# A change to a kernel

A Trainium2 kernel in raw Bass. Each change is traced through the code before it is run; then its result is given, and at the end why.

## The reference

~~~python
import numpy as np
import jax
import jax.numpy as jnp
def _softmax(x, axis=-1):
    return jax.nn.softmax(x, axis=axis)
def _gelu(x):
    return jax.nn.gelu(x, approximate=True)
def _silu(x):
    return jax.nn.silu(x)
def _sigmoid(x):
    return jax.nn.sigmoid(x)
def _layernorm(x, axis=-1, eps=1e-05):
    m = jnp.mean(x, axis=axis, keepdims=True)
    v = jnp.var(x, axis=axis, keepdims=True)
    return (x - m) / jnp.sqrt(v + eps)
def _scatter_add(tgt, idx, src, axis=0):
    return tgt.at[idx].add(src)
def _segment_sum(src, seg, n):
    return jax.ops.segment_sum(src, seg, n)
kernel_name = 'mk_adj_preln_d1_adj_r2_f6f162'
def setup_inputs(seed: int=0):
    np.random.seed(seed)
    _w = jnp.asarray
    def _rec_inputs():
        import jax
        import jax.numpy as jnp
        _gk = jax.random.key(seed)
        x = 7.22e-05 + 1 * jax.random.normal(jax.random.fold_in(_gk, 1), (1354, 512), jnp.float32)
        _a = jax.random.bernoulli(jax.random.fold_in(_gk, 2), 0.00295421, (1354, 1354))
        _a = jnp.logical_or(_a, jnp.swapaxes(_a, -1, -2))
        _a = jnp.logical_or(_a, jnp.eye(1354, dtype=bool))
        _af = _a.astype(jnp.float32)
        _d = jnp.maximum(_af.sum(-1), 1.0) ** (-0.5)
        _af = _af * _d[..., :, None] * _d[..., None, :]
        adj = _af
        return (x, adj)
    x, adj = _rec_inputs()
    def _L0_gnn_setup():
        import jax, jax.numpy as jnp
        import numpy as np
        N = 4096
        D = 512
        def adjacent_mat(adj):
            adj = adj + jnp.eye(adj.shape[0], dtype=adj.dtype)
            deg = jnp.sum(adj, axis=1)
            dinv = jnp.where(deg > 0, deg ** (-0.5), 0.0).astype(adj.dtype)
            return dinv[:, None] * adj * dinv[None, :]
        key = jax.random.key(seed)
        k1, k2 = jax.random.split(key)
        x = jax.random.normal(k1, (N, D), dtype=jnp.float32)
        Coefficient2 = 1e-08 * jnp.ones((N, N), dtype=jnp.float32)
        A = jax.random.uniform(k2, (N, N), dtype=jnp.float32)
        return {'x': x, 'Coefficient2': Coefficient2, 'A': A}
    _L0_gnn_all = _L0_gnn_setup()
    _L0_gnn_in = {k: v for k, v in _L0_gnn_all.items() if k in ()}
    del _L0_gnn_all
    return {'x': x, 'adj': adj}
def reference(x, adj):
    import jax
    import jax.numpy as jnp
    def _L0_gnn_ref(x, Coefficient2, A):
        import jax, jax.numpy as jnp
        import numpy as np
        N = 4096
        D = 512
        def adjacent_mat(adj):
            adj = adj + jnp.eye(adj.shape[0], dtype=adj.dtype)
            deg = jnp.sum(adj, axis=1)
            dinv = jnp.where(deg > 0, deg ** (-0.5), 0.0).astype(adj.dtype)
            return dinv[:, None] * adj * dinv[None, :]
        A_c = jax.lax.stop_gradient(A)
        adj = adjacent_mat((A_c + A_c.T) * 0.5)
        y = Coefficient2 @ adj
        y = y @ x
        return y
    h = jnp.maximum(_layernorm(x, axis=-1), 0.0)
    x = x + _L0_gnn_ref(h, adj, adj)
    return x
_drawn_inputs = setup_inputs
def setup_inputs(seed=0):
    import zlib
    import numpy as np
    out = dict(_drawn_inputs(seed))
    spreads = {}
    factors = {}
    for name, (base, spread) in spreads.items():
        noise = np.random.default_rng([zlib.crc32(name.encode()), seed]).standard_normal(out[name].shape)
        drawn = base * np.exp(spread * noise) if base else spread * noise
        out[name] = jnp.asarray(drawn.astype(out[name].dtype))
    for name, factor in factors.items():
        out[name] = (out[name] * factor).astype(out[name].dtype)
    return out
~~~

## The kernel

This version passes the check below. Parts that the changes do not touch are left out, as marked.

~~~python
import concourse.bass as bass
from concourse import mybir
from contextlib import ExitStack
P = 128
def graph_layer(nc: bass.Bass, x: bass.AP, A: bass.AP, AT_in: bass.AP, x_t: bass.AP, out_t: bass.AP):
    f32 = mybir.dt.float32
    f32r = mybir.dt.float32r
    ALU = mybir.AluOpType
    ACT = mybir.ActivationFunctionType
    D, N = out_t.shape
    NB = -(-N // P)
    FULL = NB - 1
    TAIL = N - FULL * P
    DUP = P - TAIL
    MIX = 3 * TAIL - P
    YROWS = A.shape[0] - NB * P
    X, Y = FULL, NB
    LO = 8
    LOC = LO * P
    HIC = N - LOC
    SECOND = [*range(LO, NB - 2), NB - 1, NB - 2]
    DB = D // P
    PIECE = 512
    PER_SLOT = 3
    HB = FULL // 2
    HALF = D // 2
    M1, M2 = slice(0, PIECE), slice(PIECE, 2 * PIECE)
    CLASSIC = 0
    P1 = CLASSIC + NB
    P2 = P1 + HB
    P6 = P2 + HB
    TAIL_11 = P6 + HB
    P7 = TAIL_11 + 1
    TAIL_2 = P7 + HB
    P4 = TAIL_2 + 1
    P5 = P4 + HB
    TAIL_12 = P5 + HB
    P3 = TAIL_12 + 1
    NPIECES = P3 + HB
    BLOCK_ORDER = ((0, 1), (2,), (3, 4))
    REST_EARLY = 3 * P
    AROWS = 6
    XBUFS = 3
    SLOTS = 3
    WARM = (14, 4, 3, 2)
    BY_KIND = 6
    TAIL_SHIFT = 16
    EPS = 1e-5
    TINY = 1.1754943508222875e-38
    FIRST_CUTS = ((0, 5 * P), (5 * P, LOC), (LOC, N))
    def rows_of(b):
        return YROWS if b == Y else P
    def cols_of(i):
        return TAIL if i == NB - 1 else P
    ctx = ExitStack()
    with ctx:
        def sb(name, shape, dt):
            return ctx.enter_context(nc.sbuf_tensor(name, shape, dt))
        def sem(name):
            return ctx.enter_context(nc.semaphore(name))
        def next_offset():
            return -(-nc.sbuf_base // 32) * 32
        def at(name, shape, dt, offset):
            return nc.alloc_sbuf_tensor_at(name, shape, dt, offset=offset)
        z_at = next_offset()
        sb("zone_z", [P, NB * 2 * D], f32)
        g_at = next_offset()
        sb("zone_g", [P, NB * 2 * D], f32)
        S = at("S", [P, AROWS, N], f32, z_at)
        x_at = z_at + -(-AROWS * N * 4 // 32) * 32
        x_in = at("x_in", [P, XBUFS, D], f32, x_at)
        xr = at("xr", [P, XBUFS, D], f32, x_at + XBUFS * D * 4)
        z = at("z", [P, NB, 2, D], f32r, z_at)
        g = at("g", [P, NB, 2, D], f32r, g_at)
        x_res = at("x_res", [P, DB, N], f32, g_at)
        t_even = at("t_even", [P, 2, HB, HALF], f32r, g_at + DB * N * 4)
        t_odd = at("t_odd", [P, 2, HB, HALF], f32r, g_at + (DB * N + 2 * HB * HALF) * 4)
        AT = sb("AT", [P, NB + 1, N], f32)
        S_hi_at = next_offset()
        sb("zone_S_hi", [P, (NB + 1) * HIC], f32)
        S_hi = at("S_hi", [P, NB + 1, HIC], f32, S_hi_at)
        t13 = sb("t13", [P, 2, HB, HALF], f32)
        t24 = at("t24", [P, 2, HB, HALF], f32, S_hi_at)
        p1_copy = sb("p1_copy", [P, 2, PIECE], f32)
# ... lines 85 to 105 left out
        bank = [ctx.enter_context(nc.psum_tensor(f"bank{b}", [P, D], f32)) for b in range(8)]
# ... lines 107 to 114 left out
        out_done = sem("out_done")
# ... lines 116 to 147 left out
        bank_done = sem("bank_done")
        z_head = sem("z_head")
        drained = sem("drained")
        piece_used = sem("piece_used")
        classic_done = sem("classic_done")
        p1_done = sem("p1_done")
        p6_done = sem("p6_done")
        c11_done = sem("c11_done")
        p7_done = sem("p7_done")
        c21_done = sem("c21_done")
        p5_done = sem("p5_done")
        c12_done = sem("c12_done")
        p1_copied = sem("p1_copied")
        p1_added = sem("p1_added")
        p6_added = sem("p6_added")
        p7_added = sem("p7_added")
        result = sem("result")
# ... lines 165 to 169 left out
        z_copied = sem("z_copied")
        t1_made = sem("t1_made")
# ... lines 172 to 176 left out
        C_SECOND = FULL + 1
        C_THIRD = C_SECOND + len(SECOND)
        PIECES = PER_SLOT * SLOTS
        LAST_OF = {P1 - 1: (classic_done, DB), P2 - 1: (p1_done, 2), P7 - 2: (p6_done, 2), TAIL_11: (c11_done, 2),
                   TAIL_2 - 1: (p7_done, 2), P5 - 1: (c21_done, 2), TAIL_12 - 1: (p5_done, 2)}
        def wait_slot(engine, c):
            before = c - SLOTS
            if before == FULL:
                engine.wait_ge(bank_done, LO)
            elif before >= 0:
                engine.wait_ge(chunk_used, before + 1 if before < FULL else before)
        def column(c):
            i = SECOND[c - C_SECOND]
            return (i - LO) * P, cols_of(i), TAIL_SHIFT if i == NB - 1 else 0
        def piece(q):
            slot = (C_SECOND + q // PER_SLOT) % SLOTS
            at_col = q % PER_SLOT * 2 * PIECE
            both = ring.rearrange("p s t c -> p s (t c)")[:, slot, at_col:at_col + 2 * PIECE]
            return both.rearrange("p (t c) -> p t c", t=2)
        def wait_piece_free(engine, q):
            before = q - PIECES
            if before < 0:
                engine.wait_ge(chunk_used, C_SECOND + q // PER_SLOT)
            elif before in LAST_OF:
                engine.wait_ge(*LAST_OF[before])
            else:
                engine.wait_ge(piece_used, before + 1 - sum(last < before for last in LAST_OF))
        block = ctx.enter_context(nc.Block())
        @block.sync
        def _(sp):
            def fetch_x(b):
                r = rows_of(b)
                if b >= XBUFS:
                    sp.wait_ge(xr_ready, b - XBUFS + 1)
                sp.dma_start(x_in[0:r, b % XBUFS, :], x[b * P:b * P + r, :]).then_inc(load_x[b], 16)
            def fetch_second_row():
                sp.dma_start(S[:, 1, 0:LOC], A[P:2 * P, 0:LOC]).then_inc(load_row[0], 16)
                sp.dma_start(AT[:, 1, 0:LOC], AT_in[P:2 * P, 0:LOC]).then_inc(load_turned_row[0], 16)
                sp.dma_start(S[:, 1, LOC:N], A[P:2 * P, LOC:N]).then_inc(load_second_hi, 16)
                sp.dma_start(AT[:, 1, LOC:N], AT_in[P:2 * P, LOC:N]).then_inc(load_second_hi, 16)
            fetch_x(0)
            for j, (c0, c1) in enumerate(FIRST_CUTS):
                sp.dma_start(AT[:, 0, c0:c1], AT_in[0:P, c0:c1]).then_inc(load_first_turned[j], 16)
            for b in range(1, NB + 1):
                r = rows_of(b)
                fetch_x(b)
                if b >= AROWS:
                    sp.wait_ge(rests, b - AROWS + 1)
                if b == 1:
                    fetch_second_row()
                    continue
                sp.dma_start(S[0:r, b % AROWS, :], A[b * P:b * P + r, :]).then_inc(load_row[b - 1], 16)
                sp.dma_start(AT[0:r, b, :], AT_in[b * P:b * P + r, :]).then_inc(load_turned_row[b - 1], 16)
            sp.wait_ge(drained, LO + SECOND.index(NB - 1) + 1)
            sp.dma_start(z[TAIL:P, X, 0, :].bitcast(f32), rest_tail[0:DUP, :].bitcast(f32)).then_inc(tail_z_done, 16)
            sp.dma_start(z[TAIL:MIX, X, 1, :].bitcast(f32),
                         rest_tail[DUP:TAIL, :].bitcast(f32)).then_inc(tail_z_done, 16)
            sp.wait_ge(chunk_used, C_THIRD - 1)
            sp.dma_start(x_res[:, :, :], x_t.rearrange("(j p) n -> p j n", p=P)).then_inc(res_done, 16)
            def store(count, j, cols):
                sp.wait_ge(result, count)
                sp.dma_start(out_t[j * P:(j + 1) * P, cols], x_res[:, j, cols]).then_inc(out_done, 16)
            for j in range(DB):
                store(j + 1, j, slice(LOC, N))
            store(DB + 1, 0, M1)
            store(DB + 2, 1, M1)
            store(DB + 3, 0, M2)
            store(DB + 4, 1, M2)
            store(DB + 5, 2, M2)
            store(DB + 6, 3, M2)
            store(DB + 7, 2, M1)
            store(DB + 8, 3, M1)
            sp.wait_ge(out_done, (DB + 8) * 16)
        @block.gpsimd
        def _(pool):
            nc.gpsimd.memset(eye2[:], 0.0).then_inc(zeroed, 1)
            nc.gpsimd.memset(neg_half[:], -0.5)
            pool.wait_ge(zeroed, 1)
            nc.gpsimd.affine_select(out=eye2[:], in_=eye2[:], compare_op=ALU.not_equal, fill=2.0, base=0,
# ... lines 256 to 277 left out
            def powers(b):
                r = rows_of(b)
                pool.wait_ge(squares_ready, b + 1)
                nc.gpsimd.tensor_scalar(base[0:r, b, 0:1], squares[0:r, b:b + 1], 1.0 / D, EPS,
                                        ALU.mult, ALU.add).then_inc(var_ready, 1)
                pool.wait_ge(var_ready, b + 1)
                pool.wait_ge(degree_ready, b + 1)
                nc.gpsimd.tensor_tensor(power[0:r, b, :], base[0:r, b, :], neg_half[0:r, :],
                                        ALU.pow).then_inc(power_ready, 1)
# ... lines 287 to 318 left out
        def _(act):
            def x_moments(b):
                r = rows_of(b)
                if b >= XBUFS:
                    act.wait_ge(g_ready, b - XBUFS + 1)
                act.wait_ge(load_x[b], 16)
                nc.scalar.activation(xr[0:r, b % XBUFS, :], x_in[0:r, b % XBUFS, :], ACT.Copy,
                                     accum_out=x_sum[0:r, b:b + 1]).then_inc(x_summed, 1)
                act.wait_ge(x_summed, b + 1)
                nc.scalar.mul(minus_mean[0:r, b:b + 1], x_sum[0:r, b:b + 1], -1.0 / D).then_inc(mean_ready, 1)
# ... lines 329 to 337 left out
            def head_first_row():
                act.wait_ge(first_summed, 1)
                c1 = FIRST_CUTS[0][1]
                nc.scalar.copy(ring[:, 0, 0, 0:c1], S[:, 0, 0:c1]).then_inc(first_head, 1)
                act.wait_ge(row_summed, 1)
                nc.scalar.copy(ring[:, 0, 0, c1:LOC], S[:, 0, c1:LOC]).then_inc(heads, 1)
            def head_row(k):
                wait_slot(act, k)
                act.wait_ge(row_summed, 2 * k + 1)
                nc.scalar.copy(ring[:, k % SLOTS, 0, 0:LOC], S[:, k % AROWS, 0:LOC]).then_inc(heads, 1)
            def scale_g(b):
                r = rows_of(b)
                act.wait_ge(scale_ready, b + 1)
                act.wait_ge(xr_ready, b + 1)
                w = HALF if b == 1 else D
                nc.scalar.activation(g[0:r, min(b, FULL), b - min(b, FULL), 0:w], xr[0:r, b % XBUFS, 0:w], ACT.Copy,
                                     scale=g_scale[0:r, b:b + 1]).then_inc(g_head, 1)
            def head_column(c):
                c0, cols, shift = column(c)
                wait_slot(act, c)
                v = ring[:, c % SLOTS, 0, shift:shift + NB * P].rearrange("p (k c) -> p k c", c=P)
                nc.scalar.copy(v[:, :, 0:cols], S_hi[:, 0:NB, c0:c0 + cols]).then_inc(heads, 1)
            def head_piece(q, k, cols):
                wait_piece_free(act, q)
                nc.scalar.copy(piece(q)[:, 0, 0:cols.stop - cols.start], AT[:, k, cols]).then_inc(heads, 1)
            def head_classic(k):
                head_piece(CLASSIC + k, k, slice(LOC, N))
            def head_p1(k):
                head_piece(P1 + k, k, M1)
            def head_p2(k):
                head_piece(P2 + k, HB + k, M1)
            def head_p6(k):
                act.wait_ge(s2_made, k + 1)
                head_piece(P6 + k, k, M1)
            def head_p7(k):
                act.wait_ge(s3_made, k + 1)
                head_piece(P7 + k, k, M1)
            def head_p4(k):
                head_piece(P4 + k, HB + k, M2)
            def head_p5(k):
                act.wait_ge(s1_made, k + 1)
                head_piece(P5 + k, k, M2)
            def head_p3(k):
                act.wait_ge(s4_made, k + 1)
                head_piece(P3 + k, HB + k, M1)
            def copy_z(i, src):
                nc.scalar.activation(t13[:, :, i, :], src.rearrange("p (h c) -> p h c", h=2), ACT.Copy,
                                     scale=d_scale[:, i:i + 1]).then_inc(z_copied, 1)
            def head_t(dst, source):
                nc.scalar.copy(dst[:, 0], source).then_inc(t_head, 1)
            def copy_p1():
                for j in range(2):
                    act.wait_ge(p1_done, j + 1)
                    nc.scalar.copy(p1_copy[:, j, :], bank[j][:, :]).then_inc(p1_copied, 1)
            def z_evac(i, src):
                r = cols_of(i)
                for part in (0,) if i < FULL else (0, 1):
                    nc.scalar.activation(z[0:r, i, part, :], src[0:r, :], ACT.Copy,
                                         scale=d_scale[0:r, i:i + 1]).then_inc(z_head, 1)
            for j, (c0, c1) in enumerate(FIRST_CUTS):
                act.dma_start(S[:, 0, c0:c1], A[0:P, c0:c1]).then_inc(load_first[j], 16)
# ... lines 399 to 417 left out
            act.wait_ge(row_summed, 2 * NB + 2)
            head_column(C_SECOND)
            head_column(C_SECOND + 1)
            act.wait_ge(rests, FULL + 1)
            act.wait_ge(g_ready, NB + 1)
            act.wait_ge(d_ready, NB)
            for i in range(LO):
                act.wait_ge(bank_done, i + 1)
                if i < HB:
                    copy_z(i, bank[i])
                z_evac(i, bank[i])
            head_column(C_SECOND + 2)
            for s, i in enumerate(SECOND):
                act.wait_ge(chunk_used, C_SECOND + s)
                z_evac(i, bank[s])
                for k in range(s * PER_SLOT, (s + 1) * PER_SLOT):
# ... lines 434 to 440 left out
            head_t(t_even, t24[:, 0])
            head_p1(HB - 1)
            for k in range(HB):
                head_p2(k)
            act.wait_ge(t3_made, HB)
            head_t(t_odd, t13[:, 1])
            for k in range(HB - 1):
                head_p6(k)
            copy_p1()
            head_p6(HB - 1)
            head_piece(TAIL_11, X, M1)
            for k in range(HB):
                head_p7(k)
            head_piece(TAIL_2, X, M2)
            head_p4(0)
            head_p4(1)
# ... lines 457 to 463 left out
            head_p5(2)
            act.wait_ge(p7_done, 2)
            head_t(t_odd, t13[:, 0])
            head_p5(3)
# ... lines 468 to 473 left out
        def _(dve):
            def add_first_rows():
# ... lines 476 to 479 left out
                for j, signal in enumerate((first_summed, row_summed)):
# ... lines 481 to 483 left out
                    nc.vector.scalar_tensor_tensor(out=S[:, 0, c0:c1], in0=S[:, 0, c0:c1], scalar=1.0,
                                                   in1=AT[:, 0, c0:c1], op0=ALU.mult, op1=ALU.add,
                                                   accum_out=first_sums[:, j:j + 1]).then_inc(signal, 1)
                dve.wait_ge(first_summed, 1)
                dve.wait_ge(row_summed, 1)
# ... lines 489 to 516 left out
            def scales(b):
                r = rows_of(b)
                dve.wait_ge(power_ready, b + 1)
                dve.wait_ge(positive_ready, b + 1)
                nc.vector.tensor_scalar(g_scale[0:r, b:b + 1], power[0:r, b, 1:2], positive[0:r, b:b + 1],
                                        power[0:r, b, 0:1], ALU.mult, ALU.mult).then_inc(scale_ready, 1)
            def first_g_factor():
                dve.wait_ge(first_rstd_ready, 1)
                dve.wait_ge(positive_ready, 1)
                nc.vector.tensor_tensor(first_factor[:, :], power[:, 0, 0:1], positive[:, 0:1],
                                        ALU.mult).then_inc(first_factor_ready, 1)
            def head_of_first_g():
                dve.wait_ge(xr_ready, 1)
                dve.wait_ge(first_factor_ready, 1)
                dve.wait_ge(power_ready, 1)
                nc.vector.tensor_scalar(g[:, 0, 0, :], xr[:, 0, :], power[:, 0, 1:2], first_factor[:, :],
                                        ALU.mult, ALU.mult).then_inc(g_head, 1)
            def right_of_second_g():
                dve.wait_ge(xr_ready, 2)
                dve.wait_ge(scale_ready, 2)
                nc.vector.tensor_scalar(g[:, 1, 0, HALF:D], xr[:, 1, HALF:D], g_scale[:, 1:2], None,
                                        ALU.mult).then_inc(second_g_right, 1)
            def rest_first_row(c0, c1, signal):
                nc.vector.tensor_tensor(ring[:, 0, 1, c0:c1], S[:, 0, c0:c1], ring[:, 0, 0, c0:c1].bitcast(f32),
                                        ALU.subtract).then_inc(signal, 1)
            def z_scale(b):
                nc.vector.tensor_tensor(d_scale[:, b:b + 1], power[:, b, 1:2], positive[:, b:b + 1],
                                        ALU.mult).then_inc(d_ready, 1)
            def rest_row(k):
                dve.wait_ge(heads, k + 1)
                nc.vector.tensor_tensor(ring[:, k % SLOTS, 1, 0:LOC], S[:, k % AROWS, 0:LOC],
                                        ring[:, k % SLOTS, 0, 0:LOC].bitcast(f32), ALU.subtract).then_inc(rests, 1)
            def mixed_tail(dst, head, source):
                return nc.vector.scalar_tensor_tensor(out=dst, in0=head, scalar=minus_rests[0:MIX, :], in1=source,
                                                      op0=ALU.mult, op1=ALU.add)
            def rest_tail_row():
                dve.wait_ge(heads, X + 1)
                dve.wait_ge(masks_ready, 3)
                mixed_tail(ring[0:MIX, X % SLOTS, 1, 0:LOC], ring[0:MIX, X % SLOTS, 0, 0:LOC].bitcast(f32),
                           S[0:MIX, Y % AROWS, 0:LOC]).then_inc(rests, 1)
            def rest_g(b):
                dve.wait_ge(g_head, b + 1)
                if b == 0:
                    dve.wait_ge(scale_ready, 1)
                if b == 1:
                    dve.wait_ge(second_g_right, 1)
                nc.vector.scalar_tensor_tensor(out=g[:, b, 1, :], in0=xr[:, b % XBUFS, :],
                                               scalar=g_scale[:, b:b + 1], in1=g[:, b, 0, :].bitcast(f32),
                                               op0=ALU.mult, op1=ALU.subtract).then_inc(g_ready, 1)
            def tail_g(b):
                r = rows_of(b)
# ... lines 568 to 570 left out
                nc.vector.tensor_scalar(xr[0:r, b % XBUFS, :], xr[0:r, b % XBUFS, :], g_scale[0:r, b:b + 1],
                                        dup_rows[0:r, :], ALU.mult, ALU.mult).then_inc(g_scaled, 1)
                dve.wait_ge(g_scaled, part + 1)
                nc.vector.scalar_tensor_tensor(out=g[0:r, FULL, part, :], in0=g[0:r, FULL, part, :].bitcast(f32),
                                               scalar=head_sign[0:r, :], in1=xr[0:r, b % XBUFS, :],
                                               op0=ALU.mult, op1=ALU.add).then_inc(g_ready, 1)
            def rest_column(c):
                c0, cols, shift = column(c)
                dve.wait_ge(heads, c + 1)
                v = ring[:, c % SLOTS, :, shift:shift + NB * P].rearrange("p t (k c) -> p t k c", c=P)
                nc.vector.tensor_tensor(v[:, 1, 0:FULL, 0:cols], S_hi[:, 0:FULL, c0:c0 + cols],
                                        v[:, 0, 0:FULL, 0:cols].bitcast(f32), ALU.subtract)
                mixed_tail(v[0:MIX, 1, FULL, 0:cols], v[0:MIX, 0, FULL, 0:cols].bitcast(f32),
                           S_hi[0:MIX, Y, c0:c0 + cols]).then_inc(rests, 1)
            def rest_piece(q, k, cols):
                both, w = piece(q), cols.stop - cols.start
                dve.wait_ge(heads, C_THIRD + q + 1)
                nc.vector.tensor_tensor(both[:, 1, 0:w], AT[:, k, cols], both[:, 0, 0:w].bitcast(f32),
                                        ALU.subtract).then_inc(rests, 1)
            def rest_tail_piece(q, cols):
                both, w = piece(q), cols.stop - cols.start
                dve.wait_ge(heads, C_THIRD + q + 1)
                mixed_tail(both[0:MIX, 1, 0:w], both[0:MIX, 0, 0:w].bitcast(f32), AT[0:MIX, Y, cols]).then_inc(rests, 1)
            def rest_classic(k):
                rest_piece(CLASSIC + k, k, slice(LOC, N))
            def less_half(out, src, f_half, i, other, signal):
                nc.vector.scalar_tensor_tensor(out=out, in0=src[:, f_half * HALF:(f_half + 1) * HALF],
                                               scalar=d_scale[:, i:i + 1], in1=other, op0=ALU.mult,
                                               op1=ALU.subtract).then_inc(signal, 1)
            def make_t1(k, src):
                dve.wait_ge(z_copied, k + 1)
                less_half(t13[:, 0, k, :], src, 1, k, t13[:, 0, k, :], t1_made)
            def make_t234(k, src):
                i = HB + k
                dve.wait_ge(t1_made, k + 1)
                less_half(t24[:, 0, k, :], src, 1, i, t13[:, 0, k, :], t2_made)
                less_half(t13[:, 1, k, :], src, 1, i, t13[:, 1, k, :], t3_made)
                dve.wait_ge(t2_made, k + 1)
                less_half(t24[:, 1, k, :], src, 0, i, t24[:, 0, k, :], t4_made)
            def rest_t(dst, source, count):
                dve.wait_ge(t_head, count)
                nc.vector.tensor_tensor(dst[:, 1], source, dst[:, 0].bitcast(f32), ALU.subtract).then_inc(t_ready, 1)
            def make_s1(k):
                nc.vector.tensor_tensor(AT[:, k, M2], AT[:, k, M2], AT[:, HB + k, M2], ALU.add).then_inc(s1_made, 1)
            def make_s2(k):
                dve.wait_ge(s1_made, k + 1)
                dve.wait_ge(rests, C_THIRD + P1 + k + 1)
                nc.vector.tensor_tensor(AT[:, k, M1], AT[:, k, M2], AT[:, k, M1], ALU.subtract).then_inc(s2_made, 1)
            def make_s4(k):
                dve.wait_ge(s2_made, k + 1)
                dve.wait_ge(rests, C_THIRD + P2 + k + 1)
                nc.vector.tensor_tensor(AT[:, HB + k, M1], AT[:, HB + k, M1], AT[:, k, M1],
                                        ALU.subtract).then_inc(s4_made, 1)
            def make_s3(k):
                dve.wait_ge(s4_made, k + 1)
                dve.wait_ge(rests, C_THIRD + P6 + k + 1)
                nc.vector.tensor_tensor(AT[:, k, M1], AT[:, HB + k, M2], AT[:, k, M1], ALU.subtract).then_inc(s3_made, 1)
            def add_p1(j0, cols):
                nc.vector.tensor_tensor(x_res[:, j0:j0 + 2, cols], x_res[:, j0:j0 + 2, cols], p1_copy[:, :, :],
                                        ALU.add).then_inc(p1_added, 1)
            def subtract_tails():
                dve.wait_ge(rests, C_THIRD + TAIL_11 + 1)
                nc.vector.tensor_tensor(AT[:, X, M1], AT[:, X, M1], AT[:, X, M2],
                                        ALU.subtract).then_inc(tail_difference, 1)
                nc.vector.tensor_tensor(AT[0:MIX, Y, M1], AT[0:MIX, Y, M1], AT[0:MIX, Y, M2],
                                        ALU.subtract).then_inc(tail_difference, 1)
            def add_bank(src, j, cols, signal):
                return nc.vector.tensor_tensor(x_res[:, j, cols], x_res[:, j, cols], src, ALU.add).then_inc(signal, 1)
            def z_rest(i, src, so_far):
                r = cols_of(i)
                dst = z[0:r, i, 1, :] if i < FULL else rest_tail[0:r, :]
                dve.wait_ge(z_head, so_far)
                nc.vector.scalar_tensor_tensor(out=dst, in0=src[0:r, :], scalar=d_scale[0:r, i:i + 1],
                                               in1=z[0:r, i, 0, :].bitcast(f32), op0=ALU.mult,
                                               op1=ALU.subtract).then_inc(drained, 1)
            nc.vector.memset(g[:, FULL, 0, :].bitcast(f32), 1.0).then_inc(warm_ready, 1)
            add_first_rows()
# ... lines 648 to 675 left out
            tail_g(X)
            scales(Y)
            tail_g(Y)
            rest_column(C_SECOND)
            rest_column(C_SECOND + 1)
            dve.wait_ge(d_ready, NB)
            for i in range(LO):
                z_rest(i, bank[i], i + 1)
                if i < HB:
                    make_t1(i, bank[i])
            rest_column(C_SECOND + 2)
            dve.wait_ge(rests, C_THIRD)
            for i in range(HB, LO):
                make_t234(i - HB, bank[i])
            so_far = LO
            for s, i in enumerate(SECOND):
# ... lines 692 to 718 left out
            for k in range(HB):
                rest_piece(P6 + k, k, M1)
                make_s3(k)
            dve.wait_ge(p1_copied, 2)
            add_p1(2, M1)
            rest_tail_piece(TAIL_11, M1)
            rest_piece(P7, 0, M1)
            rest_piece(P7 + 1, 1, M1)
            add_p1(2, M2)
            subtract_tails()
            for k in range(2, HB):
                rest_piece(P7 + k, k, M1)
            rest_tail_piece(TAIL_2, M2)
            rest_piece(P4, HB, M2)
            for j in range(2):
                dve.wait_ge(p6_done, j + 1)
                dve.wait_ge(p1_added, 1)
                add_bank(bank[2 + j][:, :], 2 + j, M1, p6_added)
            rest_piece(P4 + 1, HB + 1, M2)
            for j in range(2):
                dve.wait_ge(c11_done, j + 1)
                add_bank(bank[j][:, :], j, M1, result)
            rest_piece(P4 + 2, HB + 2, M2)
            rest_t(t_even, t24[:, 1], 3)
            add_p1(0, M2)
            rest_piece(P4 + 3, HB + 3, M2)
            rest_piece(P4 + 4, HB + 4, M2)
            rest_piece(P5, 0, M2)
            rest_piece(P5 + 1, 1, M2)
            for j in range(2):
                dve.wait_ge(p7_done, j + 1)
                dve.wait_ge(p1_added, 2)
                add_bank(bank[2 + j][:, :], 2 + j, M2, p7_added)
            rest_piece(P5 + 2, 2, M2)
            rest_t(t_odd, t13[:, 0], 4)
            rest_piece(P5 + 3, 3, M2)
            rest_piece(P5 + 4, 4, M2)
            rest_tail_piece(TAIL_12, M1)
            rest_piece(P3, HB, M1)
            rest_piece(P3 + 1, HB + 1, M1)
            for j in range(2):
                dve.wait_ge(c21_done, j + 1)
                dve.wait_ge(p1_added, 3)
                add_bank(bank[2 + j][:, :], j, M2, result)
            for k in range(2, HB):
                rest_piece(P3 + k, HB + k, M1)
            for j in range(2):
                dve.wait_ge(p5_done, j + 1)
                dve.wait_ge(p7_added, j + 1)
                add_bank(bank[4 + j][:, :], 2 + j, M2, result)
            for j in range(2):
                dve.wait_ge(c12_done, j + 1)
                dve.wait_ge(p6_added, j + 1)
                add_bank(bank[4 + j][:, :], 2 + j, M1, result)
        @block.tensor
        def _(pe):
            def product(dst, c, at_col, m, rhs, r, parts, first, final):
                stationary = ring[0:r, c % SLOTS, parts[0], at_col:at_col + m]
                return nc.tensor.matmul(dst, stationary, rhs[0:r, parts[1], :], start=first, stop=final)
            def step(k):
                pe.wait_ge(heads, k + 1)
                pe.wait_ge(g_head, k + 1)
                if k == 1:
                    pe.wait_ge(second_g_right, 1)
                if k < BY_KIND:
                    order = [(i, parts) for parts in ((0, 0), (1, 0), (0, 1)) for i in range(LO)]
                else:
                    order = [(i, parts) for i in range(LO) for parts in ((0, 0), (0, 1), (1, 0))]
                    pe.wait_ge(rests, k + 1)
                    pe.wait_ge(g_ready, k + 1)
                for i, parts in order:
                    if k == 0 and i == 0 and parts == (1, 0):
                        pe.wait_ge(first_rest, 1)
                    if k < BY_KIND and i == 0 and parts == (1, 0):
                        pe.wait_ge(rests, k + 1)
                    if k < BY_KIND and i == 0 and parts == (0, 1):
                        pe.wait_ge(g_ready, k + 1)
                    last = product(bank[i][:, :], k, i * P, P, g[:, k], P, parts, k == 0 and parts == (0, 0), False)
                last.then_inc(chunk_used, 1)
            def tail_step():
                pe.wait_ge(rests, X + 1)
                pe.wait_ge(g_ready, NB + 1)
                for half in (range(LO // 2), range(LO // 2, LO)):
                    for i in half:
                        product(bank[i][:, :], X, i * P, P, g[:, FULL], P, (0, 0), False, False)
                    for i in half:
                        product(bank[i][:, :], X, i * P, P, g[:, FULL], MIX, (1, 1), False,
                                True).then_inc(bank_done, 1)
            def second(c, dst, m):
                pe.wait_ge(rests, c + 1)
                shift = column(c)[2]
                for k in range(NB):
                    ways = ((0, 0), (0, 1), (1, 0)) if k < FULL else ((0, 0), (1, 1))
                    for parts in ways:
                        last = product(dst, c, shift + k * P, m, g[:, k], MIX if parts == (1, 1) else P, parts,
                                       k == 0 and parts == (0, 0), k == FULL and parts == ways[-1])
                last.then_inc(chunk_used, 1)
            def with_full_block(dst, q, w, stationary, first, final, reopened=False):
                moving = piece(q)
                for parts in ((0, 0), (0, 1), (1, 0)):
                    last = nc.tensor.matmul(dst, stationary(parts[0]), moving[:, parts[1], 0:w],
                                            start=first and parts == (0, 0), stop=final and parts == (1, 0),
                                            skip_group_check=reopened)
                return last
            def with_tail(dst, q, w, j, first, final, reopened=False):
                both = piece(q)
                nc.tensor.matmul(dst, z[:, X, 0, j * P:(j + 1) * P], both[:, 0, 0:w], start=first, stop=False,
                                 skip_group_check=reopened)
                return nc.tensor.matmul(dst, z[0:MIX, X, 1, j * P:(j + 1) * P], both[0:MIX, 1, 0:w], start=False,
                                        stop=final, skip_group_check=reopened)
            def wait_piece(q):
                pe.wait_ge(rests, C_THIRD + q + 1)
            def strassen(at_bank, q0, of_z, opens, done, free=None):
                for ks in BLOCK_ORDER:
                    wait_piece(q0 + ks[-1])
                    for j in range(2):
                        if free is not None and ks[0] == 0:
                            pe.wait_ge(free, j + 1)
                        for k in ks:
                            last = with_full_block(bank[at_bank + j][:, :], q0 + k, PIECE,
                                                   lambda part, j=j, k=k: of_z(k, j, part), opens and k == 0,
                                                   done is not None and k == HB - 1, not opens)
                            if k == HB - 1:
                                if done is not None:
                                    last.then_inc(done, 1)
                                elif j == 1:
                                    last.then_inc(piece_used, 1)
                            elif j == 1:
                                last.then_inc(piece_used, 1)
            def of_z(k_half, f_half):
                return lambda k, j, part: z[:, k_half * HB + k, part, f_half * HALF + j * P:f_half * HALF + (j + 1) * P]
            def of_t(t):
                return lambda k, j, part: t[:, part, k, j * P:(j + 1) * P]
            for ready, count in zip((warm_ready, row_summed, degree_ready, power_ready), WARM):
                pe.wait_ge(ready, 1)
                for _ in range(count):
                    nc.tensor.matmul(bank[LO - 1][:, :], g[:, FULL, 0, 0:P], g[:, FULL, 0, :], start=True, stop=True)
            for k in range(FULL):
                step(k)
            tail_step()
            for s, i in enumerate(SECOND):
                pe.wait_ge(drained, s + 1)
                pe.wait_ge(t1_made, s + 1)
                second(C_SECOND + s, bank[s][0:cols_of(i), :], cols_of(i))
            pe.wait_ge(drained, LO)
            pe.wait_ge(t1_made, HB)
            pe.wait_ge(t4_made, LO - HB)
            for k in range(NB):
                wait_piece(CLASSIC + k)
                if k == LO:
                    pe.wait_ge(drained, LO + 1)
                if k == FULL - 1:
                    pe.wait_ge(drained, NB)
                if k == FULL:
                    pe.wait_ge(tail_z_done, 32)
                    pe.wait_ge(t4_made, HB)
                for j in range(DB):
                    dst = bank[4 + j][:, 0:HIC]
                    if k == FULL:
                        with_tail(dst, CLASSIC + k, HIC, j, False, True).then_inc(classic_done, 1)
                        continue
                    last = with_full_block(dst, CLASSIC + k, HIC,
                                           lambda part, j=j, k=k: z[:, k, part, j * P:(j + 1) * P], k == 0, False)
                if k < FULL:
                    last.then_inc(piece_used, 1)
            strassen(0, P1, of_z(0, 0), True, p1_done)
            strassen(0, P2, of_z(1, 0), False, None, free=p1_copied)
            pe.wait_ge(t_ready, 1)
            strassen(2, P6, of_t(t_even), True, p6_done)
            wait_piece(TAIL_11)
            for j in range(2):
                with_tail(bank[j][:, :], TAIL_11, PIECE, j, False, True, True).then_inc(c11_done, 1)
            pe.wait_ge(t_ready, 2)
            strassen(2, P7, of_t(t_odd), False, p7_done, free=p6_added)
            wait_piece(TAIL_2)
            pe.wait_ge(result, DB)
            for j in range(2):
                with_tail(bank[4 + j][:, :], TAIL_2, PIECE, 2 + j, True, True)
            for j in range(2):
                pe.wait_ge(p7_added, j + 1)
                last = with_tail(bank[2 + j][:, :], TAIL_2, PIECE, j, False, False, True)
            last.then_inc(piece_used, 1)
            pe.wait_ge(t_ready, 3)
            strassen(2, P4, of_t(t_even), False, c21_done)
            pe.wait_ge(t_ready, 4)
            strassen(4, P5, of_t(t_odd), False, p5_done)
            wait_piece(TAIL_12)
            for j in range(2):
                pe.wait_ge(result, DB + 5 + j)
                with_tail(bank[4 + j][:, :], TAIL_12, PIECE, 2 + j, False, False, True)
            strassen(4, P3, of_z(1, 1), False, c12_done)
def kernel(x, adj):
    import numpy as np
    import concourse.bacc as bacc
    from concourse.bass_utils import run_bass_kernel_spmd
    nc = bacc.Bacc("TRN2", target_bir_lowering=False, num_devices=1, dynamic_dma_scratch_size=1024)
    x = np.ascontiguousarray(x)
    adj = np.ascontiguousarray(adj)
    n = x.shape[0]
    full = n // P * P
    tail = n - full
    order = np.concatenate([np.arange(n), full + np.arange(P - tail), full + np.arange(tail),
                            full + np.arange(P - tail, tail)])
    def blocks(a):
        return np.ascontiguousarray(np.pad(a[order], ((0, -len(order) % 32), (0, 0))))
    arrays, args = {}, []
    for name, a in (("x", blocks(x)), ("adj", blocks(adj)), ("adj_t", blocks(adj.T)),
                    ("x_t", np.ascontiguousarray(x.T))):
        arrays[f"in_{name}_dram"] = a
        args.append(nc.dram_tensor(f"in_{name}_dram", a.shape, mybir.dt.from_np(a.dtype), kind="ExternalInput").ap())
    args.append(nc.dram_tensor("out_t_dram", (x.shape[1], n), mybir.dt.float32, kind="ExternalOutput").ap())
    graph_layer(nc, *args)
    r = run_bass_kernel_spmd(nc, [arrays], core_ids=[0])
    return np.ascontiguousarray(r.results[0]["out_t_dram"].T)
~~~

## The check

Each version is built for the chip and then run in the instruction-level simulator with its race detector on. The run must end, and the outputs must be finite and agree with the reference within bounds. A version can fail by a data race, a semaphore race, a deadlock, NaN or inf, wrong values, a read of memory that it has not written, or a refusal by the build. The simulator fills memory that was never written with NaN and refuses most reads of bytes that still belong to an earlier tile.

## Change 1, to the kernel above

~~~diff
--- before.py
+++ after.py
@@ -37,6 +37,7 @@
     TAIL_12 = P5 + HB
     P3 = TAIL_12 + 1
     NPIECES = P3 + HB
+    END_CUTS = (slice(0, PIECE // 2), slice(PIECE // 2, PIECE))
     BLOCK_ORDER = ((0, 1), (2,), (3, 4))
     REST_EARLY = 3 * P
     AROWS = 6
@@ -73,8 +74,9 @@
         z = at("z", [P, NB, 2, D], f32r, z_at)
         g = at("g", [P, NB, 2, D], f32r, g_at)
         x_res = at("x_res", [P, DB, N], f32, g_at)
-        t_even = at("t_even", [P, 2, HB, HALF], f32r, g_at + DB * N * 4)
-        t_odd = at("t_odd", [P, 2, HB, HALF], f32r, g_at + (DB * N + 2 * HB * HALF) * 4)
+        t_at = g_at + -(-DB * N * 4 // 64) * 64
+        t_even = at("t_even", [P, 2, HB, HALF], f32r, t_at)
+        t_odd = at("t_odd", [P, 2, HB, HALF], f32r, t_at + 2 * HB * HALF * 4)
         AT = sb("AT", [P, NB + 1, N], f32)
         S_hi_at = next_offset()
         sb("zone_S_hi", [P, (NB + 1) * HIC], f32)
@@ -245,8 +247,9 @@
             store(DB + 5, 2, M2)
             store(DB + 6, 3, M2)
             store(DB + 7, 2, M1)
-            store(DB + 8, 3, M1)
-            sp.wait_ge(out_done, (DB + 8) * 16)
+            store(DB + 8, 3, END_CUTS[0])
+            store(DB + 9, 3, END_CUTS[1])
+            sp.wait_ge(out_done, (DB + 9) * 16)
         @block.gpsimd
         def _(pool):
             nc.gpsimd.memset(eye2[:], 0.0).then_inc(zeroed, 1)
@@ -385,10 +388,12 @@
                                      scale=d_scale[:, i:i + 1]).then_inc(z_copied, 1)
             def head_t(dst, source):
                 nc.scalar.copy(dst[:, 0], source).then_inc(t_head, 1)
-            def copy_p1():
-                for j in range(2):
-                    act.wait_ge(p1_done, j + 1)
-                    nc.scalar.copy(p1_copy[:, j, :], bank[j][:, :]).then_inc(p1_copied, 1)
+            def copy_p1(j):
+                act.wait_ge(p1_done, j + 1)
+                nc.scalar.copy(p1_copy[:, j, :], bank[j][:, :]).then_inc(p1_copied, 1)
+            def z_head_of_copy(i):
+                act.wait_ge(z_copied, i + 1)
+                nc.scalar.copy(z[:, i, 0, :].rearrange("p (h c) -> p h c", h=2), t13[:, :, i, :]).then_inc(z_head, 1)
             def z_evac(i, src):
                 r = cols_of(i)
                 for part in (0,) if i < FULL else (0, 1):
@@ -421,10 +426,14 @@
             act.wait_ge(rests, FULL + 1)
             act.wait_ge(g_ready, NB + 1)
             act.wait_ge(d_ready, NB)
-            for i in range(LO):
+            for i in range(HB):
                 act.wait_ge(bank_done, i + 1)
-                if i < HB:
-                    copy_z(i, bank[i])
+                copy_z(i, bank[i])
+                if i > 0:
+                    z_head_of_copy(i - 1)
+            z_head_of_copy(HB - 1)
+            for i in range(HB, LO):
+                act.wait_ge(bank_done, i + 1)
                 z_evac(i, bank[i])
             head_column(C_SECOND + 2)
             for s, i in enumerate(SECOND):
@@ -444,10 +453,13 @@
                 head_p2(k)
             act.wait_ge(t3_made, HB)
             head_t(t_odd, t13[:, 1])
-            for k in range(HB - 1):
-                head_p6(k)
-            copy_p1()
-            head_p6(HB - 1)
+            head_p6(0)
+            head_p6(1)
+            copy_p1(0)
+            head_p6(2)
+            copy_p1(1)
+            head_p6(3)
+            head_p6(4)
             head_piece(TAIL_11, X, M1)
             for k in range(HB):
                 head_p7(k)
@@ -597,9 +609,15 @@
                 nc.vector.scalar_tensor_tensor(out=out, in0=src[:, f_half * HALF:(f_half + 1) * HALF],
                                                scalar=d_scale[:, i:i + 1], in1=other, op0=ALU.mult,
                                                op1=ALU.subtract).then_inc(signal, 1)
-            def make_t1(k, src):
-                dve.wait_ge(z_copied, k + 1)
-                less_half(t13[:, 0, k, :], src, 1, k, t13[:, 0, k, :], t1_made)
+            def make_t1(k):
+                dve.wait_ge(drained, k + 1)
+                nc.vector.tensor_tensor(t13[:, 0, k, :], t13[:, 1, k, :], t13[:, 0, k, :],
+                                        ALU.subtract).then_inc(t1_made, 1)
+            def z_rest_of_copy(i):
+                dve.wait_ge(z_head, i + 1)
+                halves = z[:, i, :, :].rearrange("p t (h c) -> p t h c", h=2)
+                nc.vector.tensor_tensor(halves[:, 1], t13[:, :, i, :], halves[:, 0].bitcast(f32),
+                                        ALU.subtract).then_inc(drained, 1)
             def make_t234(k, src):
                 i = HB + k
                 dve.wait_ge(t1_made, k + 1)
@@ -679,10 +697,13 @@
             rest_column(C_SECOND)
             rest_column(C_SECOND + 1)
             dve.wait_ge(d_ready, NB)
-            for i in range(LO):
+            for i in range(HB):
+                z_rest_of_copy(i)
+                if i > 0:
+                    make_t1(i - 1)
+            make_t1(HB - 1)
+            for i in range(HB, LO):
                 z_rest(i, bank[i], i + 1)
-                if i < HB:
-                    make_t1(i, bank[i])
             rest_column(C_SECOND + 2)
             dve.wait_ge(rests, C_THIRD)
             for i in range(HB, LO):
@@ -729,11 +750,11 @@
             for k in range(2, HB):
                 rest_piece(P7 + k, k, M1)
             rest_tail_piece(TAIL_2, M2)
-            rest_piece(P4, HB, M2)
             for j in range(2):
                 dve.wait_ge(p6_done, j + 1)
                 dve.wait_ge(p1_added, 1)
                 add_bank(bank[2 + j][:, :], 2 + j, M1, p6_added)
+            rest_piece(P4, HB, M2)
             rest_piece(P4 + 1, HB + 1, M2)
             for j in range(2):
                 dve.wait_ge(c11_done, j + 1)
@@ -743,12 +764,12 @@
             add_p1(0, M2)
             rest_piece(P4 + 3, HB + 3, M2)
             rest_piece(P4 + 4, HB + 4, M2)
-            rest_piece(P5, 0, M2)
-            rest_piece(P5 + 1, 1, M2)
             for j in range(2):
                 dve.wait_ge(p7_done, j + 1)
                 dve.wait_ge(p1_added, 2)
                 add_bank(bank[2 + j][:, :], 2 + j, M2, p7_added)
+            rest_piece(P5, 0, M2)
+            rest_piece(P5 + 1, 1, M2)
             rest_piece(P5 + 2, 2, M2)
             rest_t(t_odd, t13[:, 0], 4)
             rest_piece(P5 + 3, 3, M2)
@@ -766,10 +787,12 @@
                 dve.wait_ge(p5_done, j + 1)
                 dve.wait_ge(p7_added, j + 1)
                 add_bank(bank[4 + j][:, :], 2 + j, M2, result)
-            for j in range(2):
-                dve.wait_ge(c12_done, j + 1)
-                dve.wait_ge(p6_added, j + 1)
-                add_bank(bank[4 + j][:, :], 2 + j, M1, result)
+            dve.wait_ge(c12_done, 1)
+            dve.wait_ge(p6_added, 2)
+            add_bank(bank[4][:, :], 2, M1, result)
+            for h, cols in enumerate(END_CUTS):
+                dve.wait_ge(c12_done, 2 + h)
+                add_bank(bank[5][:, cols], 3, cols, result)
         @block.tensor
         def _(pe):
             def product(dst, c, at_col, m, rhs, r, parts, first, final):
@@ -813,10 +836,10 @@
                         last = product(dst, c, shift + k * P, m, g[:, k], MIX if parts == (1, 1) else P, parts,
                                        k == 0 and parts == (0, 0), k == FULL and parts == ways[-1])
                 last.then_inc(chunk_used, 1)
-            def with_full_block(dst, q, w, stationary, first, final, reopened=False):
+            def with_full_block(dst, q, cols, stationary, first, final, reopened=False):
                 moving = piece(q)
                 for parts in ((0, 0), (0, 1), (1, 0)):
-                    last = nc.tensor.matmul(dst, stationary(parts[0]), moving[:, parts[1], 0:w],
+                    last = nc.tensor.matmul(dst[:, cols], stationary(parts[0]), moving[:, parts[1], cols],
                                             start=first and parts == (0, 0), stop=final and parts == (1, 0),
                                             skip_group_check=reopened)
                 return last
@@ -828,22 +851,27 @@
                                         stop=final, skip_group_check=reopened)
             def wait_piece(q):
                 pe.wait_ge(rests, C_THIRD + q + 1)
-            def strassen(at_bank, q0, of_z, opens, done, free=None):
+            def strassen(at_bank, q0, of_z, opens, done, free=None, tail=None):
                 for ks in BLOCK_ORDER:
                     wait_piece(q0 + ks[-1])
                     for j in range(2):
-                        if free is not None and ks[0] == 0:
-                            pe.wait_ge(free, j + 1)
+                        dst = bank[at_bank + j]
+                        if ks[0] == 0 and free is not None:
+                            signal, before = free
+                            pe.wait_ge(signal, before + j + 1)
+                        if ks[0] == 0 and tail is not None:
+                            q, f_half = tail
+                            last = with_tail(dst[:, :], q, PIECE, 2 * f_half + j, False, False, True)
+                            if q == TAIL_2 and j == 1:
+                                last.then_inc(piece_used, 1)
                         for k in ks:
-                            last = with_full_block(bank[at_bank + j][:, :], q0 + k, PIECE,
-                                                   lambda part, j=j, k=k: of_z(k, j, part), opens and k == 0,
-                                                   done is not None and k == HB - 1, not opens)
-                            if k == HB - 1:
-                                if done is not None:
+                            cuts = END_CUTS if q0 == P3 and k == HB - 1 and j == 1 else (M1,)
+                            for cols in cuts:
+                                last = with_full_block(dst, q0 + k, cols, lambda part, j=j, k=k: of_z(k, j, part),
+                                                       opens and k == 0, done is not None and k == HB - 1, not opens)
+                                if k == HB - 1 and done is not None:
                                     last.then_inc(done, 1)
-                                elif j == 1:
-                                    last.then_inc(piece_used, 1)
-                            elif j == 1:
+                            if j == 1 and (k < HB - 1 or done is None):
                                 last.then_inc(piece_used, 1)
             def of_z(k_half, f_half):
                 return lambda k, j, part: z[:, k_half * HB + k, part, f_half * HALF + j * P:f_half * HALF + (j + 1) * P]
@@ -857,11 +885,10 @@
                 step(k)
             tail_step()
             for s, i in enumerate(SECOND):
-                pe.wait_ge(drained, s + 1)
-                pe.wait_ge(t1_made, s + 1)
+                pe.wait_ge(z_copied, s + 1)
                 second(C_SECOND + s, bank[s][0:cols_of(i), :], cols_of(i))
             pe.wait_ge(drained, LO)
-            pe.wait_ge(t1_made, HB)
+            pe.wait_ge(z_copied, HB)
             pe.wait_ge(t4_made, LO - HB)
             for k in range(NB):
                 wait_piece(CLASSIC + k)
@@ -877,36 +904,29 @@
                     if k == FULL:
                         with_tail(dst, CLASSIC + k, HIC, j, False, True).then_inc(classic_done, 1)
                         continue
-                    last = with_full_block(dst, CLASSIC + k, HIC,
+                    last = with_full_block(bank[4 + j], CLASSIC + k, slice(0, HIC),
                                            lambda part, j=j, k=k: z[:, k, part, j * P:(j + 1) * P], k == 0, False)
                 if k < FULL:
                     last.then_inc(piece_used, 1)
             strassen(0, P1, of_z(0, 0), True, p1_done)
-            strassen(0, P2, of_z(1, 0), False, None, free=p1_copied)
+            strassen(0, P2, of_z(1, 0), False, None, free=(p1_copied, 0))
             pe.wait_ge(t_ready, 1)
             strassen(2, P6, of_t(t_even), True, p6_done)
             wait_piece(TAIL_11)
             for j in range(2):
                 with_tail(bank[j][:, :], TAIL_11, PIECE, j, False, True, True).then_inc(c11_done, 1)
             pe.wait_ge(t_ready, 2)
-            strassen(2, P7, of_t(t_odd), False, p7_done, free=p6_added)
+            strassen(2, P7, of_t(t_odd), False, p7_done, free=(p6_added, 0))
             wait_piece(TAIL_2)
             pe.wait_ge(result, DB)
             for j in range(2):
                 with_tail(bank[4 + j][:, :], TAIL_2, PIECE, 2 + j, True, True)
-            for j in range(2):
-                pe.wait_ge(p7_added, j + 1)
-                last = with_tail(bank[2 + j][:, :], TAIL_2, PIECE, j, False, False, True)
-            last.then_inc(piece_used, 1)
             pe.wait_ge(t_ready, 3)
-            strassen(2, P4, of_t(t_even), False, c21_done)
+            strassen(2, P4, of_t(t_even), False, c21_done, free=(p7_added, 0), tail=(TAIL_2, 0))
             pe.wait_ge(t_ready, 4)
             strassen(4, P5, of_t(t_odd), False, p5_done)
             wait_piece(TAIL_12)
-            for j in range(2):
-                pe.wait_ge(result, DB + 5 + j)
-                with_tail(bank[4 + j][:, :], TAIL_12, PIECE, 2 + j, False, False, True)
-            strassen(4, P3, of_z(1, 1), False, c12_done)
+            strassen(4, P3, of_z(1, 1), False, c12_done, free=(result, DB + 4), tail=(TAIL_12, 1))
 def kernel(x, adj):
     import numpy as np
     import concourse.bacc as bacc
~~~

### Trace

1. Hunks, in order.
   - `END_CUTS` = columns 0:256 and 256:512.
   - `t_even`/`t_odd` start moves to a multiple of 64.
   - The last store splits in two; final count is `DB + 9`.
   - `copy_p1` takes `j`; `z_head_of_copy` (ACT) is new and reads `t13`, not the bank, for blocks 0..4.
   - ACT order of `copy_p1` and `head_p6` changes.
   - `make_t1` and `z_rest_of_copy` (DVE) work from `t13`.
   - The p6 adds move before `P4`, the p7 adds before `P5`.
   - The final adds split bank 5 by `END_CUTS`.
   - `with_full_block` takes `cols`; `strassen` gains `free` pairs, `tail`, and cuts for P3.
   - PE waits on `z_copied` in place of `drained`/`t1_made`.
   - The two tail loops fold into `strassen`.

2. Space. N=1354, NB=11, DB=4, HB=5. `x_res` takes 4*1354*4 = 21664 bytes; the next multiple of 64 is 21696. Two t tensors take 10240 bytes each, ending at 42176. The zone has 11*2*512*4 = 45056, so they fit, and `x_res` is not overlapped.

3. Are the z heads right? `copy_z(i)` writes `t13[:, :, i, :]` as d*bank in two halves. `z_head_of_copy(i)` waits `z_copied` i+1 and copies both halves into `z[:, i, 0, :]` viewed [P,2,256]. Trips: i=0 only copies; i=1 copies, then makes head 0; after i=4, head 4. `z_head` reaches 5, then `z_evac` 5, 6, 7 bring it to 8 as before. ACT's waits on `rests`, `g_ready`, `d_ready` still stand ahead of the first z write over S and xr.

4. DVE side: `z_rest_of_copy(i)` waits `z_head` i+1, which ACT raises only after it waited on `z_copied`, so `t13` and the head are both complete. `halves[:, 1]` is [P,2,256], matching the inputs. `make_t1(k)` waits `drained` k+1 before overwriting `t13[:, 0, k]`, so both z readers are finished. Its value is right half minus left half, the former formula. `make_t234(k)` waits `t1_made` k+1 before it overwrites `t13[:, 1, k]`. No stale read here.

5. PE lost `drained` s+1 and `t1_made` s+1 before reusing banks 0, 1, 2 (SECOND = [8, 10, 9]). Who still reads those banks from the first pass? Only `copy_z(s)`; the other two readers now take `t13`. `z_copied` s+1 covers it. Before CLASSIC (banks 4..7), `z_copied` 5 frees bank 4, `drained` 8 and `t4_made` 3 free banks 5..7. The z operands of blocks 0..7 are covered by `drained` 8.

6. Pieces: P1=11, P2=16, P6=21, TAIL_11=26, P7=27, TAIL_2=32, P4=33, P5=38, TAIL_12=43, P3=44. Does the release count survive? For q=41, before=32, and the wait is 33-5 = 28. Increments through TAIL_2: 10+4+5+4+4+1 = 28. The TAIL_2 increment is now on the j=1 tail inside P4, before P4's first `piece_used`, so the order holds. Earlier TAIL_2 readers are earlier PE matmuls, and the skill's "TensorE: Matmul & The Clock Gate" says matmuls complete in program order. TAIL_12 needs no release, since the last before is 48-9 = 39.

7. Deadlock by the moved waits? P6 needs pieces to 25 and `t_ready` 1, both issued before DVE's p6 wait. P7 needs pieces 27..31 and `p6_added`; those pieces are issued ahead. The p7 adds follow piece 37, whose predecessor 28 is released by P7 itself. P4 waits `p7_added`, now available earlier. `head_t` for the third `t_ready` is partly in left-out ACT lines, but they are unchanged. `copy_p1(0)` needs only P1 pieces 11..15; head_p6(2)=23 waits for piece 14 and head_p6(3)=24 for `p1_done` 2. No cycle.

8. P3's `free=(result, DB + 4)` waits 9 and 10, the p5 adds of banks 4 and 5, as the removed loop did. `tail=(TAIL_12, 1)` gives z columns of 2+j; `(TAIL_2, 0)` gives j. P4's free waits `p7_added` j+1. Same sums as before.

9. Stores: result reaches DB+7 for row 2 M1, DB+8 and DB+9 for the halves of row 3. Stores number 4+9 = 13, and `(DB + 9) * 16` = 208. Columns 0:256 of `x_res[:, 3]` are not touched by the second add.

10. The end of P3. In block (3, 4) with j=0, k=4 closes bank 4 and `c12_done` becomes 1. With j=1, k=4, `cuts = END_CUTS`: three matmuls write `bank[5][:, 0:256]` and the last raises `c12_done` to 2. PE then goes straight on to three matmuls into `bank[5][:, 256:512]`, raising it to 3. Does anything keep DVE off the bank meanwhile? DVE does `dve.wait_ge(c12_done, 2 + h)`: with h=0 it passes at 2 and runs `add_bank(bank[5][:, cols], 3, cols, result)`, reading columns 0:256 of bank 5 on all partitions. PE waits for nothing between the cuts.

11. Are disjoint columns enough? Bank 5 is 512 fp32, one 2 KiB bank. The skill's "PSUM — Partial Sum Buffer" says a TensorE write and a VectorE read of the same bank and quadrant collide even at disjoint columns, raise PSUM_COLLISION, and spoil the read. All four quadrants are shared. Three 256-column matmuls remain when the signal fires, so the window is real. The other bank reads checked in these steps follow the whole bank's last matmul; for example `p1_done` j+1 frees bank j while PE moves to another bank.

12. Could the halves otherwise be wrong? Each cut accumulates into its own columns with start false, so values are sound without the collision. The split is the single unordered pair found.

13. Weighing: z from `t13`, the dropped bank waits, piece counts and the folded tails all close. The remaining fault is bank 5, read by DVE after `c12_done` 2 while PE writes its second half with no order between them. The forecast is a data race of the PSUM bank kind; the doubt is only whether the detector looks by bank or by address.

Verdict before the run: it fails with a data race (chance of passing: 23 in 100).

### Result

The version failed with a data race.

~~~text
PsumBankConflict: PSUM bank conflict (core 0): DVE READ(bank5) and the earlier PE WRITE(bank5) both use PSUM bank 5, partitions 0-31, and nothing orders them: the earlier instruction is PE instruction #732 and engine DVE is only synchronized with PE instructions through #729.
Prior Instruction I-1950 :  PE Matmult out=[dt.float32@bank5_set+256:[[512, 128], [1, 256]]] in=[dt.float32r@ring_set+256:[[9216, 128], [1, 256]], dt.float32r@z_52_set+10112:[[11264, 128], [1, 128]]] start_tensor_calc=False stop_tensor_calc=True tile_size=(128, 128) tile_position=(0, 0)  update:S[c12_done]++1
Current Instruction I-1105 : DVE TensorTensor wait:S[c12_done]>=2 out=[dt.float32@x_res_54_set+4062:[[5416, 128], [1, 256]]] in=[dt.float32@x_res_54_set+4062:[[5416, 128], [1, 256]], dt.float32@bank5_set:[[512, 128], [1, 256]]] op=AluOpType.add  update:S[result]++1
~~~

## Trying a fix

Steps 10 and 11 found it: PE #729 is the third matmul of columns 0:256, raising `c12_done` to 2; #732 is the last at `bank5_set+256`. DVE's `c12_done>=2` orders it through #729 only. The read must follow #732, so both halves must wait for 3.

~~~diff
--- before.py
+++ after.py
@@ -792,5 +792,5 @@
             add_bank(bank[4][:, :], 2, M1, result)
             for h, cols in enumerate(END_CUTS):
-                dve.wait_ge(c12_done, 2 + h)
+                dve.wait_ge(c12_done, 3)
                 add_bank(bank[5][:, cols], 3, cols, result)
         @block.tensor
~~~

Count 3 comes from the last PE write to bank 5, so neither half add can meet a matmul there. PE raises `c12_done` three times without waiting on these adds, so no deadlock follows. The split adds and stores stay, with `result` ending at `DB + 9`. Bank 4 is already closed at count 1. The remaining risk is a fault hidden in the earlier hunks, though their counts close when retraced. Chance of passing: 93 in 100.

The patched version passed the check.

The run confirms that bank 5's halves pass when both wait for count 3; the patched version was not run on a chip. This cures the fault and gives up the overlap of the first half's add with the second half's matmuls. The split adds and stores stay. PE's cut in `strassen` now serves no separate reader, and `h` is unused; both could go, if the adds then wait for `c12_done` 2, since without the cut it is raised only twice. The other hunks passed only together, so none is proven alone.

## Why change 1 failed

The rule comes from the message and from the Trainium skill's "PSUM — Partial Sum Buffer": two engines must be kept apart by bank and quadrant, not by address. Before the change, one full-width block closed bank 5, and its add waited for that block's signal, after which PE wrote the bank no more.

A chip would be exposed too (not run): the skill reports `PSUM_COLLISION` and wrong read data for a TensorE write beside a VectorE read, disjoint columns included.

The trace in hindsight. The forecast was right. Steps 10 and 11 decided it and hold. Step 5 miscounts: besides `copy_z`, three readers of those banks now take `t13`, not two. They are the z head, the z rest and `make_t1`. Its conclusion stands, since `copy_z(s)` is the only one left on the bank.

Recounted and holding: `t_odd` ends at 42176 of 45056 bytes; piece 41 waits `piece_used` 28, which equals 10+4+5+4+4+1; P3 waits `result` 9 and 10; the stores add up to 13 and 208.

Step 7 rested partly on left-out ACT lines for the third `t_head`. The result settles the doubt left in step 13: the detector works by bank. The patched version keeps the `t13`-based z, the `z_copied` waits, the folded tails and the split stores, and it passed with all of them, so no second fault showed in the simulator.

To carry over. When a final accumulation is cut by columns so that another engine can start on the first part, check whether both parts lie in one PSUM bank and quadrant. If they do, the first part's signal does not make the read safe while TensorE still writes the other part.
